# A change to a kernel

A Trainium2 kernel in Tile for eight cores. Each change is traced through the code before it is run; then its result is given, and at the end why.

## The inputs

From the reference program:

~~~python
kernel_name = 'mk_prb_d1_jaxref_r8_73f4d4'
~~~

The reference program's inputs, by name, type and shape, before any split over the cores:

~~~text
L0_attn_hidden_states: bfloat16 [32, 256, 128]
L0_attn_ln1_g: bfloat16 [128]
L0_attn_ln1_b: bfloat16 [128]
L0_attn_ln2_g: bfloat16 [128]
L0_attn_ln2_b: bfloat16 [128]
L0_attn_q_U: bfloat16 [128, 16, 48]
L0_attn_q_V: bfloat16 [16, 48, 8]
L0_attn_q_b: bfloat16 [16, 8]
L0_attn_k_U: bfloat16 [128, 16, 48]
L0_attn_k_V: bfloat16 [16, 48, 8]
L0_attn_k_b: bfloat16 [16, 8]
L0_attn_v_U: bfloat16 [128, 16, 48]
L0_attn_v_V: bfloat16 [16, 48, 8]
L0_attn_v_b: bfloat16 [16, 8]
L0_attn_out_U: bfloat16 [128, 96]
L0_attn_out_V: bfloat16 [96, 128]
L0_attn_out_b: bfloat16 [128]
L0_attn_fc1_U: bfloat16 [128, 64]
L0_attn_fc1_V: bfloat16 [64, 512]
L0_attn_fc1_b: bfloat16 [512]
L0_attn_fc2_U: bfloat16 [512, 64]
L0_attn_fc2_V: bfloat16 [64, 128]
L0_attn_fc2_b: bfloat16 [128]
L0_ffn_Wr: bfloat16 [128, 9]
L0_ffn_Wg: bfloat16 [9, 128, 352]
L0_ffn_Wu: bfloat16 [9, 128, 352]
L0_ffn_Wd: bfloat16 [9, 352, 128]
~~~

## The kernel

This version passes the check below. Parts that the changes do not touch are left out, as marked.

~~~python
import numpy as np
import ml_dtypes
import concourse.bass as bass
import concourse.tile as tile
from concourse import mybir
from concourse.kernels.custom_comms.mesh import tile_mesh_allgather_device
BF = mybir.dt.bfloat16
F32 = mybir.dt.float32
F16 = mybir.dt.float16
I32 = mybir.dt.int32
U16 = mybir.dt.uint16
U32 = mybir.dt.uint32
AF = mybir.ActivationFunctionType
ALU = mybir.AluOpType
AX = mybir.AxisListType
N_CORES = 8
NB = 4
S = 256
D = 128
T = NB * S
NT = T // 128
H, DH, R = 16, 8, 48
E, I, CAP = 9, 352, 320
NSLOT = E * CAP
NCH = NSLOT // 16
NEG = -30000.0
SHIFT = -30.0
KEYS = list(range(8)) + list(range(8, 32, 4)) + list(range(32, 256, 16))
NK0, NK1 = sum(k < 128 for k in KEYS), len(KEYS)
EPS = 1e-5
def input_shard_spec():
    return {"L0_attn_hidden_states": (("core_a", "core_b", "hbm"), None, None)}
def _pack(parts):
    offs, cols, o = {}, [], 0
    for name, a in parts:
        a = np.asarray(a, np.float32).reshape(128, -1)
        offs[name] = (o, o + a.shape[1])
        o += a.shape[1]
        cols.append(a)
    return offs, np.concatenate(cols, 1)
def _constants():
    p = np.arange(128)
    maskT = np.where(p[:, None] > p[None, :], NEG, 0.0)
    keys = np.array(KEYS)
    sub0 = np.where(keys[None, :NK0] > p[:, None], NEG, 0.0)
    sub1 = np.where(keys[None, :] > 128 + p[:, None], NEG, 0.0)
# ... lines 47 to 58 stand in the diff
        ("iota16", np.tile(np.arange(16)[None], (128, 1))),
        ("mod16", (p[:, None] % 16 == p[None, :] % 16)),
    ])
    ff = _pack([
# ... lines 63 to 68 stand in the diff
    return bf, hf, ff
def bc(ap, axis, n):
    u = ap.unsqueeze(axis)
    shape = list(u.shape)
    shape[axis] = n
    return u.broadcast_to(shape)
def kernel(tc, ins, outs):
    nc = tc.nc
    g = {k.replace("L0_attn_", "").replace("L0_ffn_", ""): v[:] for k, v in ins.items()}
    (bo, bnp), (ho, hnp), (fo, fnp) = _constants()
    cb_d = nc.inline_tensor(bnp.astype(ml_dtypes.bfloat16), name="cst_bf")
    ch_d = nc.inline_tensor(hnp.astype(np.float16), name="cst_hf")
    cf_d = nc.inline_tensor(fnp.astype(np.float32), name="cst_ff")
    from contextlib import ExitStack
# ... lines 83 to 96 stand in the diff
            else:
                nc.scalar.activation(out, in_, AF.Copy)
        x = sb("x", [128, NT, D])
        xsrc = g["hidden_states"].rearrange("b (p t) d -> p b (t d)", t=2)
        xv = x[:].rearrange("p (b t) d -> p b (t d)", t=2)
        nc.sync.dma_start(out=xv[:, 0:2], in_=xsrc[:, 0:2])
        cb = sb("cb", [128, bnp.shape[1]])
        nc.scalar.dma_start(out=cb[:], in_=cb_d[:, :])
# ... lines 105 to 140 stand in the diff
            nc.sync.dma_start(out=wg[:, e0:e0 + 3, 0:352], in_=g["Wg"][e0:e0 + 3].rearrange("e h i -> h e i"))
            nc.sync.dma_start(out=wu[:, e0:e0 + 3, 0:352], in_=g["Wu"][e0:e0 + 3].rearrange("e h i -> h e i"))
            if e0 == 0:
                nc.sync.dma_start(out=wd01[:].rearrange("p e c h -> p e (c h)"), in_=g["Wd"][:, 0:256, :].rearrange("e (p c) h -> p e (c h)", c=2))
                nc.sync.dma_start(out=wd2[:], in_=g["Wd"][:, 256:352, :].rearrange("e p h -> p e h"))
        oU = sb("oU", [128, 96]); nc.sync.dma_start(out=oU[:], in_=g["out_U"][:, :])
        oV = sb("oV", [96, 128]); nc.sync.dma_start(out=oV[:], in_=g["out_V"][:, :])
        f1U = sb("f1U", [128, 64]); nc.sync.dma_start(out=f1U[:], in_=g["fc1_U"][:, :])
        f1V = sb("f1V", [64, 512]); nc.sync.dma_start(out=f1V[:], in_=g["fc1_V"][:, :])
        f2U = sb("f2U", [128, 4, 64]); nc.sync.dma_start(out=f2U[:], in_=g["fc2_U"].rearrange("(c p) r -> p c r", p=128))
        f2V = sb("f2V", [64, 128]); nc.sync.dma_start(out=f2V[:], in_=g["fc2_V"][:, :])
        rowv = sb("rowv", [1, 6, D])
        nc.sync.dma_start(out=rowv[:, 0], in_=g["out_b"].unsqueeze(0))
        nc.sync.dma_start(out=rowv[:, 1], in_=g["fc2_b"].unsqueeze(0))
        nc.sync.dma_start(out=rowv[:, 2:6].rearrange("p a b -> p (a b)"), in_=g["fc1_b"].unsqueeze(0))
        warm = sb("warm", [128, 2], F32)
        nc.vector.memset(warm[:], 1.0)
        nc.scalar.activation(warm[:], warm[:], AF.Sqrt)
        nc.vector.memset(wg[:, :, 352:384], 0.0)
        nc.vector.memset(wu[:, :, 352:384], 0.0)
        va = sb("va", [128, NT, H, DH + 1])
# ... lines 162 to 234 stand in the diff
        M = sb("M", [128, NT, E])
        nc.vector.tensor_tensor(M[:], mask[:, :, 0], mask[:, :, 1], ALU.add)
        pps = psml([128, NT, E])
        nc.tensor.matmul(pps[:], C["tri"], M[:], start=True, stop=False)
        for k in range(1, NT):
            nc.tensor.matmul(pps[:, k:NT], C["ones"], M[:, 0:NT - k], start=False, stop=(k == NT - 1))
        posC = sb("posC", [128, NT, E], F32)
        nc.vector.tensor_tensor(posC[:], pps[:], CF["eC"].rearrange("p (t e) -> p t e", e=E), ALU.add)
        prod = sb("prod", [128, NT, 2, E], F32)
        nc.vector.tensor_tensor(prod[:], mask[:], bc(posC[:], 2, 2), ALU.mult)
        slot = sb("slot", [128, NT, 2], F32)
        nc.vector.tensor_reduce(slot[:], prod[:], AX.X, ALU.add)
        nc.vector.tensor_scalar(slot[:], slot[:], float(NSLOT - 1), None, ALU.min)
        sl_i = sb("sl_i", [128, 3, NT * 2], I32)
# ... lines 249 to 257 stand in the diff
        nc.vector.tensor_tensor(ob[:], bc(CH["iota16"], 1, NT * 2), bc(ab[:, 1], 2, 16), ALU.is_equal)
        nc.vector.tensor_tensor(ob[:].rearrange("p (t k) b -> p t (k b)", k=2), ob[:].rearrange("p (t k) b -> p t (k b)", k=2), bc(CF["tokid"], 2, 32), ALU.mult)
        oa = sb("oa", [128, NT * 2, NCH], F16)
        for i in range(NT * 2):
            nc.vector.tensor_scalar(oa[:, i], CH["iota"], ab[:, 0, i:i + 1], None, ALU.is_equal)
        tps = psml([16, NCH])
        for i in range(NT * 2):
            nc.tensor.matmul(tps[:], ob[:, i], oa[:, i], start=(i == 0), stop=(i == NT * 2 - 1))
        tok16 = sb("tok16", [16, NCH], F16)
# ... lines 267 to 324 stand in the diff
        nc.vector.tensor_copy(kc[:, :, 8:14], kTb[:, :, 8:32:4])
# ... lines 326 to 332 stand in the diff
        bst2 = sb("bst2", [128, NT, 6], F32)
        mv2 = sb("mv2", [128, NT, 2], F32)
        nmT = sb("nmT", [128, NB, 2, 128])
        for b in range(NB):
            nps = psml([128, 2, 128], BF)
            for s in range(2):
                t = 2 * b + s
                nk = (NK0, NK1)[s]
                ps = psml([128, H, nk])
                nc.tensor.matmul(ps[:], qT[:, t * 128:(t + 1) * 128], kbd[:, b, :, 0:nk], start=True, stop=False)
                nc.tensor.matmul(ps[:], ident, bc(C["sub%d" % s], 1, H), start=False, stop=True)
# ... lines 344 to 372 stand in the diff
            pv = psml([128, 2, H, DH + 1])
            for s in range(2):
                for hd in range(H):
                    gq, j = divmod(hd, 4)
                    hf, gi = divmod(gq, 2)
                    if s == 0:
                        nc.tensor.matmul(pv[:, s, hd], pts["A", hf][:, gi, j], va[:, 2 * b, hd], start=True, stop=True)
                    else:
                        nc.tensor.matmul(pv[:, s, hd], pts["B", hf][:, gi, j], va[:, 2 * b, hd], start=True, stop=False)
                        nc.tensor.matmul(pv[:, s, hd], pts["C", hf][:, gi, j], va[:, 2 * b + 1, hd], start=False, stop=True)
            nc.vector.reciprocal(rec[:, 2 * b:2 * b + 2], pv[:, :, :, DH])
            ctx = wk.tile([128, 2, H, DH], BF, name="ctx")
            nc.vector.tensor_tensor(ctx[:], pv[:, :, :, 0:DH], bc(rec[:, 2 * b:2 * b + 2], 3, DH), ALU.mult)
            ps = psml([128, 2, 128], BF)
            for s in range(2):
                nc.tensor.transpose(ps[:, s], ctx[:, s].rearrange("p h e -> p (h e)"), ident)
            cT = ctxT[:, b * S:(b + 1) * S]
            nc.vector.tensor_scalar(cT, ps[:].rearrange("p a b -> p (a b)"), PC["v_b"], None, ALU.add)
            ps = psml([128, 2, 128])
            for s in range(2):
                nc.tensor.matmul(ps[:, s], cT[:, s:S:2], Wo[:], start=True, stop=False)
                nc.tensor.matmul(ps[:, s], C["ones"][0:1, :], rowv[:, 0], start=False, stop=True)
            nc.vector.tensor_tensor(h[:, 2 * b:2 * b + 2], ps[:], xn[:, 2 * b:2 * b + 2], ALU.add)
            for t in (2 * b, 2 * b + 1):
# ... lines 397 to 425 stand in the diff
            out = sb(name, [m, k])
            cp("s", out[:], ps[:])
            return out
        oUT = tr_small("oUT", oU[:], 128, 96)
        Wo = sb("Wo", [128, 128])
        ps = psml([128, 128])
        nc.tensor.matmul(ps[:], oUT[:], oV[:], start=True, stop=True)
        cp("s", Wo[:], ps[:])
        f1UT = tr_small("f1UT", f1U[:], 128, 64)
        W1 = sb("W1", [128, 512])
        ps = psml()
        nc.tensor.matmul(ps[:], f1UT[:], f1V[:], start=True, stop=True)
        cp("s", W1[:], ps[:])
        ps = psml([64, 4, 128], BF)
        for c in range(4):
            nc.tensor.transpose(ps[:, c], f2U[:, c], ident)
        f2UT = sb("f2UT", [64, 4, 128])
        cp("s", f2UT[:], ps[:])
        ps = psml([128, 4, 128])
        for c in range(4):
            nc.tensor.matmul(ps[:, c], f2UT[:, c], f2V[:], start=True, stop=True)
        W2 = sb("W2", [128, 4, 128])
        cp("s", W2[:], ps[:])
        v2 = sb("v2", [128, NT], F32)
        rs2 = sb("rs2", [128, NT], F32)
        x2 = sb("x2", [128, NT, D])
        x2T = sb("x2T", [128, T])
        hm = sb("hm", [128, NB, 4, S])
        acc = sb("acc", [128, NT, D], F32)
        res = sb("res", [128, NT, D])
        yc = sb("yc", [128, 2052])
        for c0, c1 in ((0, 42), (42, 84), (84, 129)):
            n = min(c1 * 16, 2052) - c0 * 16
            nc.gpsimd.indirect_copy(yc[:, c0 * 16:c0 * 16 + n], yT[:], cidx[:, c0:c1], i_know_this_is_slow=True)
        odst = outs[0].rearrange("(r b) (p t) d -> p r b (t d)", r=N_CORES, t=2)
        mhalf = sb("mhalf", [128, 2], F32)
        nc.gpsimd.memset(mhalf[:], -0.5)
        def mlp(b):
            tt = slice(2 * b, 2 * b + 2)
            nc.vector.tensor_scalar(v2[:, tt], mv2[:, tt, 1], EPS, None, ALU.add)
            nc.gpsimd.tensor_tensor(rs2[:, tt], v2[:, tt], mhalf[:], ALU.pow)
            nc.gpsimd.tensor_tensor(acc[:, tt], x[:, tt], h[:, tt], ALU.add)
            for t in (2 * b, 2 * b + 1):
                nc.vector.tensor_scalar(x2[:, t], h[:, t], mv2[:, t, 0:1], rs2[:, t:t + 1], ALU.subtract, ALU.mult)
            ps = psml([128, 2, 128], BF)
            for i in range(2):
                nc.tensor.transpose(ps[:, i], x2[:, 2 * b + i], ident)
            cols = slice(b * S, b * S + S)
            nc.vector.tensor_scalar(x2T[:, cols], ps[:].rearrange("p a b -> p (a b)"), PC["ln2_g"], PC["ln2_b"], ALU.mult, ALU.add)
            p = pbig()
            for c in range(4):
                po = p[:, c // 2, (c % 2) * 256:(c % 2) * 256 + 256]
                nc.tensor.matmul(po, W1[:, c * 128:(c + 1) * 128], x2T[:, cols], start=True, stop=False)
                nc.tensor.matmul(po, rowv[:, 2 + c], C["ones"][0:1, 0:1].broadcast_to([1, 256]), start=False, stop=True)
            nc.scalar.activation(hm[:, b].rearrange("p c s -> p (c s)"), p[:].rearrange("p a b -> p (a b)"), AF.Gelu_apprx_tanh)
            mp = psml([128, 2, 128])
            for s in range(2):
                for c in range(4):
                    nc.tensor.matmul(mp[:, s], hm[:, b, c, s * 128:(s + 1) * 128], W2[:, c], start=(c == 0), stop=False)
                nc.tensor.matmul(mp[:, s], C["ones"][0:1, :], rowv[:, 1], start=False, stop=True)
            yp = psml([128, 2, 2, 128])
            for k in range(2):
                for s in range(2):
                    o0 = b * 512 + k * 256 + s * 128
                    nc.tensor.matmul(yp[:, k, s], yc[:, o0:o0 + 128], ident, start=True, stop=True)
            for s in range(2):
                t = 2 * b + s
                nc.vector.scalar_tensor_tensor(acc[:, t], yp[:, 0, s], wgt[:, 0, t:t + 1], acc[:, t], ALU.mult, ALU.add)
                nc.vector.scalar_tensor_tensor(acc[:, t], yp[:, 1, s], wgt[:, 1, t:t + 1], acc[:, t], ALU.mult, ALU.add)
            nc.vector.tensor_tensor(res[:, tt], mp[:], acc[:, tt], ALU.add)
        def send(b0, n):
            w = n * 256
            every = sb("every%d" % b0, [128, N_CORES, w])
            tile_mesh_allgather_device(tc, every[:], res[:, 2 * b0:2 * b0 + 2 * n].rearrange("p t d -> p (t d)"), "R p f -> S p R f", replica_groups=[list(range(8))])
            for q in range(n):
                (nc.sync if q else nc.scalar).dma_start(out=odst[:, :, b0 + q], in_=every[:, :, q * 256:(q + 1) * 256])
        p1 = scores(1)
        attend(0, pend)
        p2 = scores(2)
        attend(1, p1)
# ... lines 506 to 515 left out
~~~

## The check

Each version is built for the chip and then run in the instruction-level simulator with its race detector on. The run must end, and the outputs must be finite and agree with the reference within bounds. A version can fail by a data race, a semaphore race, a deadlock, NaN or inf, wrong values, a read of memory that it has not written, or a refusal by the build. The simulator fills memory that was never written with NaN and refuses most reads of bytes that still belong to an earlier tile. Tile gives a tile its slot at its first write; tiles of one tag take their slots in the order in which the code first writes them, while other ready work may be reordered; a deadlock over slots is found when the kernel is built. The race detector takes semaphore waits and drains, with what follows from them, as order. Queue order serves between TensorE's matmuls and transposes, except in the row-tile case below; on another engine it does not order a compute instruction's write after an earlier compute instruction's read, whatever the distance. It also counts as data races, when nothing orders them, two engines on one PSUM bank and 32-partition quadrant, reads included; two matmuls from different row tiles of one tiling mode into one bank and quadrant; and two Pool instructions in which different Q7 cores both read or both write the same 16 partitions, the cores being counted from each operand's start partition. A wait on an engine's compute instruction covers its earlier compute instructions. Most reads of SBUF or PSUM bytes last written under another tensor's name are refused, padding included.

## Change 1, to the kernel above

~~~diff
--- before.py
+++ after.py
@@ -47,12 +47,10 @@
     sel = (p[:, None] % 32 == np.arange(4)[None])
     tri = (p[:, None] < p[None, :])
     headmask = (p[:, None] // DH == np.arange(H)[None])
-    rows = np.arange(6)[None, :] * 128 + p[:, None]
-    vmask = (rows[:, :, None] // R == np.arange(H)[None, None])
+    vmask = (p[:, None] // 48 == np.arange(2)[None])
     bf = _pack([
-        ("ident", np.eye(128)), ("vmask", vmask), ("ones", np.ones((128, 128))),
+        ("ident", np.eye(128)), ("ones", np.ones((128, 128))),
         ("maskT", maskT), ("sub0", sub0), ("sub1", sub1), ("sel", sel), ("headmask", headmask), ("tri", tri),
-        ("strip", ((p[:, None] % 32) // DH == np.arange(4)[None])),
     ])
     hf = _pack([
         ("iota", np.tile(np.arange(NCH)[None], (128, 1))),
@@ -63,6 +61,7 @@
         ("iota9", np.tile(np.arange(E)[None], (128, 1))),
         ("eC", np.tile(np.tile(np.arange(E) * CAP, NT)[None], (128, 1))),
         ("tokid", np.arange(NT)[None] * 128 + p[:, None]),
+        ("vmask", vmask),
         ("qh", (p[:, None] // 16 == np.arange(8)[None])),
         ("strip", ((p[:, None] % 32) // DH == np.arange(4)[None])),
     ])
@@ -83,14 +82,13 @@
     with ExitStack() as st:
         sp = st.enter_context(tc.sbuf_pool(name="sb", bufs=1))
         wk = st.enter_context(tc.sbuf_pool(name="wk", bufs=3))
-        big = st.enter_context(tc.psum_pool(name="big", bufs=2))
-        sml = st.enter_context(tc.psum_pool(name="sml", bufs=4))
         def sb(name, shape, dt=BF):
             return sp.tile(shape, dt, name=name)
+        pools = {}
         def pbig():
-            return big.tile([128, 2, 512], F32, name="pb")
+            return pools["big"].tile([128, 2, 512], F32, name="pb")
         def psml(shape=(128, 512), dt=F32):
-            return sml.tile(list(shape), dt, name="ps")
+            return pools["sml"].tile(list(shape), dt, name="ps")
         def cp(eng, out, in_):
             if eng == "v":
                 nc.vector.tensor_copy(out, in_)
@@ -105,36 +103,37 @@
         nc.sync.dma_start(out=xv[:, 2:4], in_=xsrc[:, 2:4])
         C = {k: cb[:, a:b] for k, (a, b) in bo.items()}
         Us, Vs = {}, {}
-        for n, e in (("k", nc.scalar), ("q", nc.sync), ("v", nc.sync)):
+        for n in "kqv":
             Us[n] = sb(n + "U", [128, H * R])
+            Vs[n] = sb(n + "V", [96, 8, DH])
+        def load_u(n, e):
             e.dma_start(out=Us[n][:], in_=g[n + "_U"].rearrange("d h r -> d (h r)"))
-        for n in "kqv":
-            Vs[n] = sb(n + "V", [128, 6, DH])
         def load_v(n, e):
-            e.dma_start(out=Vs[n][:], in_=g[n + "_V"].rearrange("h r e -> (h r) e").rearrange("(c p) e -> p c e", p=128))
-        wr = sb("wr", [128, E])
-        nc.gpsimd.dma_start(out=wr[:], in_=g["Wr"][:, :])
-        load_v("k", nc.gpsimd)
-        load_v("q", nc.gpsimd)
+            e.dma_start(out=Vs[n][:], in_=g[n + "_V"].rearrange("(c z) r e -> (z r) c e", z=2))
+        load_u("k", nc.sync)
+        load_v("k", nc.scalar)
+        load_u("q", nc.sync)
+        load_v("q", nc.scalar)
+        load_u("v", nc.sync)
         load_v("v", nc.sync)
+        wr = sb("wr", [128, E + 1])
+        nc.gpsimd.memset(wr[:, E:E + 1], 1.0)
+        nc.gpsimd.dma_start(out=wr[:, 0:E], in_=g["Wr"][:, :])
+        colv = sb("colv", [128, 12])
+        pcols = ["ln1_g", "ln1_b", "k_b", "q_b", "v_b", "ln2_g", "ln2_b"]
         cf = sb("cf", [128, fnp.shape[1]], F32)
-        nc.gpsimd.dma_start(out=cf[:], in_=cf_d[:, :])
         CF = {k: cf[:, a:b] for k, (a, b) in fo.items()}
+        for o, n in enumerate(pcols):
+            if o == 2:
+                nc.gpsimd.dma_start(out=cf[:], in_=cf_d[:, :])
+            src = g[n]
+            if len(src.shape) == 2:
+                src = src.rearrange("h e -> (h e)")
+            with nc.allow_non_contiguous_dma(reason="small per-partition vectors"):
+                nc.gpsimd.dma_start(out=colv[:, o:o + 1], in_=src.unsqueeze(1))
         ch = sb("ch", [128, hnp.shape[1]], F16)
         nc.sync.dma_start(out=ch[:], in_=ch_d[:, :])
         CH = {k: ch[:, a:b] for k, (a, b) in ho.items()}
-        colv = sb("colv", [128, 12])
-        pcols = [("ln1_g", 1), ("ln1_b", 1), ("k_b", 1), ("q_b", 1), ("v_b", 1), ("ln2_g", 1), ("ln2_b", 1)]
-        o = 0
-        pc = {}
-        for n, w in pcols:
-            src = g[n]
-            if len(src.shape) == 2:
-                src = src.rearrange("h e -> (h e)")
-            pc[n] = (o, o + w)
-            with nc.allow_non_contiguous_dma(reason="small per-partition vectors"):
-                nc.gpsimd.dma_start(out=colv[:, o:o + w], in_=src.rearrange("(c p) -> p c", p=128))
-            o += w
         wg = sb("wg", [128, E, 384]); wu = sb("wu", [128, E, 384])
         wd01 = sb("wd01", [128, E, 2, 128]); wd2 = sb("wd2", [96, E, 128])
         for e0 in (0, 3, 6):
@@ -162,73 +161,91 @@
         nc.vector.memset(va[:, :, :, DH:DH + 1], 1.0)
         negm = sb("negm", [128, NT, 4, 32])
         nc.vector.memset(negm[:], 0.0)
+        colf = sb("colf", [128, 12], F32)
+        PC = {n: colf[:, i:i + 1] for i, n in enumerate(pcols + ["q_bs"])}
+        ident = C["ident"]
+        start = ExitStack()
+        pools["sml"] = start.enter_context(tc.psum_pool(name="start", bufs=8))
+        def seq(ap, t0):
+            return ap[:, t0 * 128:(t0 + 4) * 128].rearrange("p (b s t) -> p b t s", b=2, t=2)
+        def transposed(src):
+            ps = psml([128, NT, 128], BF)
+            for t in range(NT):
+                nc.tensor.transpose(ps[:, t], src[:, t], ident)
+            return ps
+        xT = sb("xT", [128, T])
+        ps = transposed(x)
+        for t0 in (0, 4):
+            cp("s", xT[:, t0 * 128:(t0 + 4) * 128], ps[:, t0:t0 + 4].rearrange("p a b -> p (a b)"))
+        lps = psml([128, NT + 1, E + 1])
+        nc.tensor.matmul(lps[:, NT], C["ones"], wr[:], start=True, stop=True)
+        for t in range(NT):
+            nc.tensor.matmul(lps[:, t], xT[:, t * 128:(t + 1) * 128], wr[:], start=True, stop=True)
         bst = sb("bst", [128, NT, 6], F32)
         mv = sb("mv", [128, NT, 2], F32)
         vv = sb("vv", [128, 2, NT], F32)
         rr = sb("rr", [128, 2, NT], F32)
         xn = sb("xn", [128, NT, D])
         xs = sb("xs", [128, NT, D])
-        mean, var = mv[:, :, 0], mv[:, :, 1]
-        r0, r1 = rr[:, 0], rr[:, 1]
+        r0 = rr[:, 0]
         for t0 in (0, 4):
             tt = slice(t0, t0 + 4)
             for t in range(t0, t0 + 4):
                 nc.vector.bn_stats(bst[:, t], x[:, t])
+            for t in range(t0, t0 + 4):
                 nc.vector.bn_aggr(mv[:, t], bst[:, t])
             nc.vector.tensor_scalar(vv[:, 0, tt], mv[:, tt, 1], EPS, None, ALU.add)
             nc.vector.tensor_scalar(vv[:, 1, tt], mv[:, tt, 1], 1.0 + EPS, EPS * EPS, ALU.mult, ALU.add)
             nc.scalar.activation(vv[:, :, tt], vv[:, :, tt], AF.Sqrt)
+        xnT = sb("xnT", [128, T])
+        yT = sb("yT", [128, NSLOT])
+        nc.vector.tensor_copy(colf[:, 0:2], colv[:, 0:2])
+        UT, Vb, W = {}, {}, {}
+        for n in "kqv":
+            Vb[n] = sb(n + "Vb", [96, 8, 2, DH])
+            for z in range(2):
+                nc.gpsimd.tensor_scalar(Vb[n][:, :, z], Vs[n][:], CF["vmask"][0:96, z:z + 1], None, ALU.mult)
+            if n == "k":
+                nc.gpsimd.tensor_copy(colf[:, 2:7], colv[:, 2:7])
+                nc.gpsimd.tensor_scalar(colf[:, 7:8], colv[:, 3:4], 1.0 / np.sqrt(DH), None, ALU.mult)
+        for t in range(NT):
+            nc.gpsimd.tensor_scalar(xn[:, t], x[:, t], mv[:, t, 0:1], rr[:, 0, t:t + 1], ALU.subtract, ALU.mult)
+        def merge_weight(n):
+            ps = psml([96, 8, 128], BF)
+            for c in range(8):
+                nc.tensor.transpose(ps[:, c], Us[n][:, c * 96:(c + 1) * 96], ident)
+            UT[n] = sb(n + "UT", [96, 8, 128])
+            cp("s", UT[n][:], ps[:])
+            ps = psml([128, 8, 16])
+            for c in range(8):
+                nc.tensor.matmul(ps[:, c], UT[n][:, c], Vb[n][:, c].rearrange("p z e -> p (z e)"), start=True, stop=True)
+            W[n] = sb("W" + n, [128, 128])
+            nc.scalar.activation(W[n][:], ps[:].rearrange("p c e -> p (c e)"), AF.Copy, scale=1.0 / np.sqrt(DH) if n == "q" else 1.0)
+        merge_weight("k")
+        merge_weight("q")
+        for t0 in (0, 4):
+            tt = slice(t0, t0 + 4)
             nc.vector.reciprocal(rr[:, :, tt], vv[:, :, tt])
             for t in range(t0, t0 + 4):
                 nc.vector.tensor_scalar(xs[:, t], x[:, t], mv[:, t, 0:1], rr[:, 1, t:t + 1], ALU.subtract, ALU.mult)
-        colf = sb("colf", [128, 12], F32)
-        nc.gpsimd.tensor_copy(colf[:, 0:o], colv[:, 0:o])
-        nc.gpsimd.tensor_scalar(colf[:, o:o + 1], colf[:, pc["q_b"][0]:pc["q_b"][1]], 1.0 / np.sqrt(DH), None, ALU.mult)
-        pc["q_bs"] = (o, o + 1)
-        PC = {n: colf[:, a:b] for n, (a, b) in pc.items()}
-        xnT = sb("xnT", [128, T])
-        yT = sb("yT", [128, NSLOT])
-        ident = C["ident"]
-        def transpose_into(src_tiles, consume, n=4):
-            for t0 in range(0, len(src_tiles), n):
-                ps = psml([128, n, 128], BF)
-                for i in range(n):
-                    nc.tensor.transpose(ps[:, i], src_tiles[t0 + i], ident)
-                consume(t0, ps)
-        def seq(ap, t0):
-            return ap[:, t0 * 128:(t0 + 4) * 128].rearrange("p (b s t) -> p b t s", b=2, t=2)
-        def tiles(ps):
-            return ps[:].rearrange("p (b t) s -> p b t s", t=2)
-        xT = sb("xT", [128, T])
-        transpose_into([x[:, t] for t in range(NT)], lambda t0, ps: cp("s", xT[:, t0 * 128:(t0 + 4) * 128], ps[:].rearrange("p a b -> p (a b)")))
         x1T = sb("x1T", [128, T])
-        transpose_into([xs[:, t] for t in range(NT)], lambda t0, ps: nc.scalar.activation(
-            seq(x1T, t0), tiles(ps), AF.Identity, scale=PC["ln1_g"], bias=PC["ln1_b"]))
-        lps = psml([128, 81])
-        for t in range(NT):
-            nc.tensor.matmul(lps[:, t * 9:t * 9 + 9], xT[:, t * 128:(t + 1) * 128], wr[:], start=True, stop=True)
-        nc.tensor.matmul(lps[:, 72:81], C["ones"], wr[:], start=True, stop=True)
+        ps = transposed(xs)
+        for t0 in (0, 4):
+            nc.scalar.activation(seq(x1T, t0), ps[:, t0:t0 + 4].rearrange("p (b t) s -> p b t s", t=2), AF.Identity, scale=PC["ln1_g"], bias=PC["ln1_b"])
         csum = sb("csum", [128, E], F32)
-        nc.vector.tensor_copy(csum[:], lps[:, 72:81])
+        nc.vector.tensor_scalar(csum[:], lps[:, NT, 0:E], 1.0 / D, None, ALU.mult)
+        xsum = sb("xsum", [128, NT], F32)
+        nc.vector.tensor_copy(xsum[:], lps[:, 0:NT, E])
         mcs = sb("mcs", [128, NT, E], F32)
-        nc.vector.tensor_tensor(mcs[:], bc(mean, 2, E), bc(csum[:], 1, NT), ALU.mult)
+        nc.vector.tensor_tensor(mcs[:], bc(xsum[:], 2, E), bc(csum[:], 1, NT), ALU.mult)
         lg = sb("lg", [128, NT, E], F32)
-        nc.vector.tensor_tensor(lg[:], lps[:, 0:72].rearrange("p (t e) -> p t e", e=E), mcs[:], ALU.subtract)
+        nc.vector.tensor_tensor(lg[:], lps[:, 0:NT, 0:E], mcs[:], ALU.subtract)
         mx = sb("mx", [128, NT, 8], F32)
         mi = sb("mi", [128, NT, 8], U32)
         for t in range(NT):
             nc.vector.max(mx[:, t], lg[:, t])
+        for t in range(NT):
             nc.vector.max_index(mi[:, t], mx[:, t], lg[:, t])
-        dl = sb("dl", [128, NT], F32)
-        nc.vector.tensor_tensor(dl[:], mx[:, :, 1], mx[:, :, 0], ALU.subtract)
-        nc.vector.tensor_tensor(dl[:], dl[:], r0, ALU.mult)
-        ex = sb("ex", [128, NT], F32)
-        nc.scalar.activation(ex[:], dl[:], AF.Exp)
-        wgt = sb("wgt", [128, 2, NT], F32)
-        den = sb("den", [128, NT], F32)
-        nc.vector.tensor_scalar(den[:], ex[:], 1.0, None, ALU.add)
-        nc.vector.reciprocal(wgt[:, 0], den[:])
-        nc.vector.tensor_tensor(wgt[:, 1], ex[:], wgt[:, 0], ALU.mult)
         mask = sb("mask", [128, NT, 2, E], F32)
         for k in range(2):
             nc.vector.tensor_tensor(mask[:, :, k], bc(CF["iota9"], 1, NT), bc(mi[:, :, k], 2, E), ALU.is_equal)
@@ -249,9 +266,6 @@
         nc.vector.tensor_copy(sl_i[:, 0], slot[:].rearrange("p t k -> p (t k)"))
         nc.vector.tensor_scalar(sl_i[:, 1], sl_i[:, 0], 4, None, ALU.logical_shift_right)
         nc.vector.tensor_scalar(sl_i[:, 2], sl_i[:, 0], 15, None, ALU.bitwise_and)
-        for t in range(NT):
-            nc.vector.tensor_scalar(xn[:, t], x[:, t], mv[:, t, 0:1], rr[:, 0, t:t + 1], ALU.subtract, ALU.mult)
-        transpose_into([xn[:, t] for t in range(NT)], lambda t0, ps: cp("s", xnT[:, t0 * 128:(t0 + 4) * 128], ps[:].rearrange("p a b -> p (a b)")))
         ab = sb("ab", [128, 2, NT * 2], F32)
         nc.vector.tensor_copy(ab[:], sl_i[:, 1:3])
         ob = sb("ob", [128, NT * 2, 16], F16)
@@ -267,58 +281,25 @@
         nc.vector.tensor_copy(tok16[:], tps[:])
         tps = psml([128, NCH])
         nc.tensor.matmul(tps[:], CH["mod16"][0:16, :], tok16[:], start=True, stop=True)
+        ps = transposed(xn)
+        for t0 in (0, 4):
+            cp("s", xnT[:, t0 * 128:(t0 + 4) * 128], ps[:, t0:t0 + 4].rearrange("p a b -> p (a b)"))
         gidx = sb("gidx", [128, NCH], U16)
         nc.vector.tensor_copy(gidx[:], tps[:])
         xg = sb("xg", [128, NSLOT])
         GW = 3 * CAP
         for k in range(3):
             nc.gpsimd.indirect_copy(xg[:, k * GW:(k + 1) * GW], xnT[:], gidx[:, k * GW // 16:(k + 1) * GW // 16], i_know_this_is_slow=True)
-        srhs = sb("srhs", [128, 2, 2, NT, 8], F16)
-        for k in range(2):
-            for w in range(2):
-                nc.vector.scalar_tensor_tensor(
-                    srhs[:, w, k], bc(ab[:, w].rearrange("p (t k) -> p t k", k=2)[:, :, k], 2, 8),
-                    16.0 if w == 0 else 1.0, bc(CF["qh"], 1, NT), ALU.mult, ALU.mult)
-        sps = psml([128, 128])
-        for w in range(2):
-            nc.tensor.matmul(sps[:], CH["mod16"], srhs[:, w].rearrange("p k t q -> p (k t q)"), start=(w == 0), stop=(w == 1))
-        cidx = sb("cidx", [128, 129], U16)
-        nc.gpsimd.memset(cidx[:, 128:129], 0)
-        for k in range(2):
-            nc.vector.tensor_copy(cidx[:, 0:128].rearrange("p (b k c) -> p k b c", b=NB, k=2)[:, k], sps[:].rearrange("p (k b c) -> p k b c", k=2, b=NB)[:, k])
-        W = {}
-        for n in "qkv":
-            ut = sb(n + "UT", [128, 6, 128])
-            for c0, nn in ((0, 4), (4, 2)):
-                ps = psml([128, nn, 128], BF)
-                for i in range(nn):
-                    nc.tensor.transpose(ps[:, i], Us[n][:, (c0 + i) * 128:(c0 + i + 1) * 128], ident)
-                cp("s" if n != "k" else "v", ut[:, c0:c0 + nn], ps[:])
-            vbd = sb(n + "Vbd", [128, 6, H, DH])
-            vm = C["vmask"].rearrange("p (c h) -> p c h", c=6)
-            nc.gpsimd.tensor_tensor(vbd[:], bc(Vs[n][:], 2, H), bc(vm, 3, DH), ALU.mult)
-            ps = psml([128, 128])
-            for c in range(6):
-                nc.tensor.matmul(ps[:], ut[:, c], vbd[:, c].rearrange("p h e -> p (h e)"), start=(c == 0), stop=(c == 5))
-            W[n] = sb("W" + n, [128, 128])
-            cp("s", W[n][:], ps[:])
-        def proj(w):
-            p = pbig()
+        def proj(w, out, bias):
             for hh in range(2):
-                nc.tensor.matmul(p[:, hh], w[:], x1T[:, hh * 512:(hh + 1) * 512], start=True, stop=True)
-            return p[:].rearrange("p a b -> p (a b)")
+                cols = slice(hh * 512, hh * 512 + 512)
+                p = psml()
+                nc.tensor.matmul(p[:], w[:], x1T[:, cols], start=True, stop=True)
+                nc.scalar.activation(out[:, cols], p[:], AF.Identity, bias=bias)
         kT = sb("kT", [128, T])
-        nc.scalar.activation(kT[:], proj(W["k"]), AF.Identity, bias=PC["k_b"])
+        proj(W["k"], kT, PC["k_b"])
         qT = sb("qT", [128, T])
-        nc.scalar.activation(qT[:], proj(W["q"]), AF.Identity, scale=1.0 / np.sqrt(DH), bias=PC["q_bs"])
-        qj = sb("qj", [128, 4, T])
-        for j in range(4):
-            nc.vector.tensor_scalar(qj[:, j], qT[:], CF["strip"][:, j:j + 1], None, ALU.mult)
-        for t0 in (0, 4):
-            ps = psml([128, 4, H, DH])
-            for i in range(4):
-                nc.tensor.matmul(ps[:, i].rearrange("p h e -> p (h e)"), x1T[:, (t0 + i) * 128:(t0 + i + 1) * 128], W["v"][:], start=True, stop=True)
-            nc.scalar.activation(va[:, t0:t0 + 4, :, 0:DH], ps[:], AF.Copy)
+        proj(W["q"], qT, PC["q_bs"])
         kc = sb("kc", [128, NB, NK1])
         kTb = kT[:].rearrange("p (b s) -> p b s", b=NB)
         nc.vector.tensor_copy(kc[:, :, 0:8], kTb[:, :, 0:8])
@@ -326,7 +307,7 @@
         nc.vector.tensor_copy(kc[:, :, 14:28], kTb[:, :, 32:256:16])
         kbd = sb("kbd", [128, NB, H, NK1])
         for b in range(NB):
-            nc.gpsimd.tensor_tensor(kbd[:, b], bc(C["headmask"], 2, NK1), bc(kc[:, b], 1, H), ALU.mult)
+            (nc.vector if b == 0 else nc.gpsimd).tensor_tensor(kbd[:, b], bc(C["headmask"], 2, NK1), bc(kc[:, b], 1, H), ALU.mult)
         h = sb("h", [128, NT, D], F32)
         rec = sb("rec", [128, NT, H], F32)
         ctxT = sb("ctxT", [128, T])
@@ -344,29 +325,64 @@
                 nc.vector.tensor_reduce(negm[:, t, :, 0:4], ps[:].rearrange("p (g j) k -> p g j k", g=4), AX.X, ALU.max, negate=True)
                 nc.tensor.transpose(nps[:, s], negm[:, t].rearrange("p g j -> p (g j)"), ident)
             cp("v", nmT[:, b], nps[:])
+        qj = sb("qj", [128, 4, T])
+        for j in range(4):
+            nc.vector.tensor_scalar(qj[:, j], qT[:], CF["strip"][:, j:j + 1], None, ALU.mult)
+        merge_weight("v")
+        for t0 in (0, 4):
+            ps = psml([128, 4, H, DH])
+            for i in range(4):
+                nc.tensor.matmul(ps[:, i].rearrange("p h e -> p (h e)"), x1T[:, (t0 + i) * 128:(t0 + i + 1) * 128], W["v"][:], start=True, stop=True)
+            nc.scalar.activation(va[:, t0:t0 + 4, :, 0:DH], ps[:], AF.Copy)
+        dl = sb("dl", [128, NT], F32)
+        nc.vector.tensor_tensor(dl[:], mx[:, :, 1], mx[:, :, 0], ALU.subtract)
+        nc.vector.tensor_tensor(dl[:], dl[:], r0, ALU.mult)
+        ex = sb("ex", [128, NT], F32)
+        nc.scalar.activation(ex[:], dl[:], AF.Exp)
+        wgt = sb("wgt", [128, 2, NT], F32)
+        den = sb("den", [128, NT], F32)
+        nc.vector.tensor_scalar(den[:], ex[:], 1.0, None, ALU.add)
+        nc.vector.reciprocal(wgt[:, 0], den[:])
+        nc.vector.tensor_tensor(wgt[:, 1], ex[:], wgt[:, 0], ALU.mult)
+        srhs = sb("srhs", [128, 2, 2, NT, 8], F16)
+        for k in range(2):
+            for w in range(2):
+                nc.vector.scalar_tensor_tensor(
+                    srhs[:, w, k], bc(ab[:, w].rearrange("p (t k) -> p t k", k=2)[:, :, k], 2, 8),
+                    16.0 if w == 0 else 1.0, bc(CF["qh"], 1, NT), ALU.mult, ALU.mult)
+        sps = psml([128, 128])
+        for w in range(2):
+            nc.tensor.matmul(sps[:], CH["mod16"], srhs[:, w].rearrange("p k t q -> p (k t q)"), start=(w == 0), stop=(w == 1))
+        cidx = sb("cidx", [128, 129], U16)
+        nc.gpsimd.memset(cidx[:, 128:129], 0)
+        for k in range(2):
+            nc.vector.tensor_copy(cidx[:, 0:128].rearrange("p (b k c) -> p k b c", b=NB, k=2)[:, k], sps[:].rearrange("p (k b c) -> p k b c", k=2, b=NB)[:, k])
+        start.close()
+        pools["big"] = st.enter_context(tc.psum_pool(name="big", bufs=3))
+        pools["sml"] = st.enter_context(tc.psum_pool(name="sml", bufs=2))
         def scores(b):
             pts = {}
             for blk, (tb, sbk) in (("A", (0, 0)), ("B", (0, 1)), ("C", (1, 1))):
                 diag = tb == sbk
                 ks = b * S + tb * 128
                 qs = b * S + sbk * 128
+                p = [pbig(), pbig()]
+                if diag:
+                    for gq in range(4):
+                        nc.tensor.matmul(p[gq // 2][:, gq % 2], ident, bc(C["maskT"], 1, 4), start=True, stop=False)
+                for j in range(4):
+                    for gq in range(4):
+                        g32 = gq * 32
+                        nc.tensor.matmul(p[gq // 2][:, gq % 2, j * 128:(j + 1) * 128], kT[g32:g32 + 32, ks:ks + 128], qj[g32:g32 + 32, j, qs:qs + 128],
+                                         start=(not diag and j == 0), stop=False)
+                for j in range(4):
+                    for gq in range(4):
+                        g32 = gq * 32
+                        nc.tensor.matmul(p[gq // 2][:, gq % 2, j * 128:(j + 1) * 128], C["sel"][g32:g32 + 32, j:j + 1].broadcast_to([32, 128]), nmT[g32:g32 + 32, b, sbk],
+                                         start=False, stop=(j == 3))
                 for hf in range(2):
-                    p = pbig()
-                    if diag:
-                        for gi in range(2):
-                            nc.tensor.matmul(p[:, gi], ident, bc(C["maskT"], 1, 4), start=True, stop=False)
-                    for j in range(4):
-                        for gi in range(2):
-                            g32 = (2 * hf + gi) * 32
-                            nc.tensor.matmul(p[:, gi, j * 128:(j + 1) * 128], kT[g32:g32 + 32, ks:ks + 128], qj[g32:g32 + 32, j, qs:qs + 128],
-                                             start=(not diag and j == 0), stop=False)
-                    for j in range(4):
-                        for gi in range(2):
-                            g32 = (2 * hf + gi) * 32
-                            nc.tensor.matmul(p[:, gi, j * 128:(j + 1) * 128], C["sel"][g32:g32 + 32, j:j + 1].broadcast_to([32, 128]), nmT[g32:g32 + 32, b, sbk],
-                                             start=False, stop=(j == 3))
                     pt = wk.tile([128, 2, 4, 128], BF, name="pt%s%d" % (blk, hf), bufs=2)
-                    nc.scalar.activation(pt[:].rearrange("p a j s -> p (a j s)"), p[:].rearrange("p a s -> p (a s)"), AF.Exp, bias=SHIFT)
+                    nc.scalar.activation(pt[:].rearrange("p a j s -> p (a j s)"), p[hf][:].rearrange("p a s -> p (a s)"), AF.Exp, bias=SHIFT)
                     pts[blk, hf] = pt
             return pts
         def attend(b, pts):
@@ -397,29 +413,24 @@
                 nc.vector.bn_stats(bst2[:, t], h[:, t])
                 nc.vector.bn_aggr(mv2[:, t], bst2[:, t])
         pend = scores(0)
+        HC = CAP // 2
         for e in range(E):
-            rhs = xg[:, e * CAP:(e + 1) * CAP]
-            gp = pbig()
-            for c in range(2):
-                nc.tensor.matmul(gp[:, c, 0:CAP], wg[:, e, c:256:2], rhs, start=True, stop=True)
-            up = pbig()
-            for c in range(2):
-                nc.tensor.matmul(up[:, c, 0:CAP], wu[:, e, c:256:2], rhs, start=True, stop=True)
-            sg = wk.tile([128, 3, CAP], BF, name="sg")
-            hid = wk.tile([128, 3, CAP], BF, name="hid")
-            nc.scalar.activation(sg[:, 0:2], gp[:, :, 0:CAP], AF.Silu)
-            nc.vector.tensor_tensor(hid[:, 0:2], up[:, :, 0:CAP], sg[:, 0:2], ALU.mult)
-            g2 = psml()
-            nc.tensor.matmul(g2[:, 0:CAP], wg[:, e, 256:384], rhs, start=True, stop=True)
-            u2 = psml()
-            nc.tensor.matmul(u2[:, 0:CAP], wu[:, e, 256:384], rhs, start=True, stop=True)
-            nc.scalar.activation(sg[:, 2], g2[:, 0:CAP], AF.Silu)
-            nc.vector.tensor_tensor(hid[:, 2], u2[:, 0:CAP], sg[:, 2], ALU.mult)
+            gp, up = pbig(), pbig()
+            for w, p in ((wg, gp), (wu, up)):
+                for c in range(3):
+                    for hh in range(2):
+                        rhs = xg[:, e * CAP + hh * HC:e * CAP + (hh + 1) * HC]
+                        nc.tensor.matmul(p[:, hh, c * HC:(c + 1) * HC], w[:, e, 256:384] if c == 2 else w[:, e, c:256:2], rhs, start=True, stop=True)
+            sg = wk.tile([128, 2, 3 * HC], BF, name="sg")
+            hid = wk.tile([128, 2, 3 * HC], BF, name="hid")
+            nc.scalar.activation(sg[:], gp[:, :, 0:3 * HC], AF.Silu)
+            nc.vector.tensor_tensor(hid[:], up[:, :, 0:3 * HC], sg[:], ALU.mult)
             yp = psml()
-            nc.tensor.matmul(yp[:, 0:CAP], wd01[:, e, 0], hid[:, 0], start=True, stop=False)
-            nc.tensor.matmul(yp[:, 0:CAP], wd01[:, e, 1], hid[:, 1], start=False, stop=False)
-            nc.tensor.matmul(yp[:, 0:CAP], wd2[:, e], hid[0:96, 2], start=False, stop=True)
-            cp("s" if e % 2 else "v", yT[:, e * CAP:(e + 1) * CAP], yp[:, 0:CAP])
+            for hh in range(2):
+                for c in range(3):
+                    k, wd = (96, wd2[:, e]) if c == 2 else (128, wd01[:, e, c])
+                    nc.tensor.matmul(yp[:, hh * HC:(hh + 1) * HC], wd, hid[0:k, hh, c * HC:(c + 1) * HC], start=(c == 0), stop=(c == 2))
+            cp("s", yT[:, e * CAP:(e + 1) * CAP], yp[:, 0:CAP])
         def tr_small(name, src, k, m):
             ps = psml([m, k], BF)
             nc.tensor.transpose(ps[:], src, ident)
~~~

### Trace

1. The hunks in order.
 - Constants: `vmask` becomes `(p // 48 == arange(2))` and moves from the bf16 pack to the fp32 pack; bf16 `strip` goes.
 - Pools: `big`(2) and `sml`(4) become a `pools` dictionary.
 - Loads: `Vs` becomes [96, 8, 8], `wr` gains a tenth column, `colv` takes single-column DMAs, `cf` is loaded between them.
 - Start section: PSUM pool `start` with 8 buffers; `transposed`, `lps` [128, 9, 10], `colf`, `Vb`, `merge_weight`; `xn` moves to Pool and earlier; `reciprocal(rr...)` moves later; `xsum` replaces the mean.
 - Routing: the `wgt`, `srhs`, `cidx`, `qj` and value blocks move down; `xnT` is filled after the second `tps`.
 - `kbd` for b = 0 goes to the Vector engine.
 - `start.close()`, then `big`(3) and `sml`(2). `scores` holds two `pb` tiles.
 - Expert loop: CAP 320 is split into halves of 160.

2. Constants. `CF["vmask"]` is 128×2; rows 0–47 select z = 0, 48–95 select z = 1, and only `[0:96, z:z + 1]` is read. `C["vmask"]` has no printed reader left, and the printed `strip` reader is `CF["strip"]`. Closed.

3. Does the V load match the U chunks? `"(c z) r e -> (z r) c e"` with z = 2: the steps are z 384, r 8, and 48·8 = 384, so (z r) is one dim of 96 at step 8. Partition z·48 + r of chunk c is head 2c + z. `Us[n][:, c * 96:(c + 1) * 96]` has the same order. For c = 0, `Vb[:, 0]` puts head 0 in columns 0–7 and head 1 in 8–15; for c = 7, heads 14 and 15 land in columns 112–127. W is right. The q scale moved from the projection into W, and `q_bs` is still scaled, from `colv[:, 3:4]`, which is `q_b` in `pcols`. Closed.

4. `wr` and `lps`. The memset writes column 9 and the DMA writes 0:9, so all ten are written. `lps` is 90 fp32 = 360 bytes, in one bank. Each matmul is a complete group; the Trainium skill's PSUM page says that a `first_mm` clears bits, not data, so earlier columns survive. `xsum · csum / D` equals mean · csum. Closed.

5. PSUM totals. `start` uses 8 one-bank slots; its largest tiles are 8·128·2 = 2048 bytes, exactly a bank. Later, 3·2 + 2 = 8 banks. Both fit. After `start.close()` only SBUF results (`nmT`, `cidx` and `va` among them) are carried on. Closed.

6. Statistics. Who writes `rr`, and when? The first loop over t0 = 0, 4 writes `bst`, `mv`, `vv`, and ends with `nc.scalar.activation(vv[:, :, tt], vv[:, :, tt], AF.Sqrt)`. It no longer holds a reciprocal. `rr = sb("rr", [128, 2, NT], F32)` only names the tile.

7. The next reader is
 `nc.gpsimd.tensor_scalar(xn[:, t], x[:, t], mv[:, t, 0:1], rr[:, 0, t:t + 1], ALU.subtract, ALU.mult)`
 for t = 0 to 7, placed after the `Vb` loop. For t = 0 it needs `rr[:, 0, 0:1]`, for t = 3 column 3, for t = 7 column 7. Then come `def merge_weight`, `merge_weight("k")`, `merge_weight("q")`, and only afterwards `nc.vector.reciprocal(rr[:, :, tt], vv[:, :, tt])`. Could another line write `rr` first? `r0 = rr[:, 0]` is a view; `merge_weight` touches `Us`, `UT`, `Vb`, `W` and PSUM. No printed line does.

8. Could the scheduler put the reciprocal ahead of the Pool reads? Dependencies follow the order in which instructions are traced. The eight reads come first and the reciprocal second, so the edge is write-after-read: the reciprocal must wait for the reads. Nothing gives the reads a producer. The engines differ, but that does not help, since the semaphore that is generated holds the Vector engine back. On every schedule the reads meet an `rr` with no written bytes; the tile has not even had the first write that gives it a slot.

9. What would follow if the read went through? 1/std would be NaN fill; `xn` feeds `xnT`, `xg` and, through `xn[:, 2 * b:2 * b + 2]`, `h`. The fault is the unwritten read itself, before any output. The slot question could make it show at build time instead, but the cause is the same.

10. The `xs` reads of `rr[:, 1, t:t + 1]` follow the reciprocal in the same loop, and the `r0` read in `dl` comes later still. Those close.

11. `colf`. Columns 0:2 are written by the Vector copy, 2:7 and 7:8 by Pool, all ahead of `PC["ln1_g"]`, `PC["k_b"]` and `PC["q_bs"]` being read. Closed.

12. `scores`: do row tiles share a bank? gq = 0..3 go to `p[0][:, 0]`, `p[0][:, 1]`, `p[1][:, 0]`, `p[1][:, 1]`, four banks for four row strips. On each bank the first matmul carries start: the mask when diagonal, j = 0 otherwise; later columns overwrite on clear bits, and the `sel` matmuls add. Two of three `pb` slots are held at a time. Closed.

13. Experts. 3·160 = 480 columns fit in a 512-column bank. For hh = 1, c = 2 the output is columns 320–479 of the second bank, and `hid[0:96, ...]` meets `wd2` of 96 rows. `yp` finishes hh = 0 before hh = 1 clears bits. e = 8 reads `xg` up to 9·320 = 2880 = NSLOT. Closed.

14. `mlp` under two `ps` slots: the transpose tile is freed by `x2T`, then `mp` and `yp` take the two slots and both end at the `res` add. The callers in the omitted tail are not judged.

15. Weighing: layouts, banks and groups hold. One fault is certain on every schedule: the Pool `xn` loop reads `rr` ahead of the only lines that write it. The forecast is a refused read of memory never written; NaN, or a build stop over the tile without a slot, are the less likely ways for it to appear.

Verdict before the run: it reads memory that it has not written, or goes out of bounds (chance of passing: 4 in 100).

### Result

The version read memory that it had not written, or went out of bounds.

~~~text
concourse.bass_interp.WorkerFailure: Worker process crashed during simulation: 1 (exit code 1), 2 (exit code 1), 3 (exit code 1), 4 (exit code 1), 5 (exit code 1), 6 (exit code 1), 7 (exit code 1), 8 (exit code 1)
Worker 1 raised RuntimeError: Attempt to read data for sbuf tensor rr_198 (id: 37) accessed memory that's uninitialized
(The other workers' errors are in this exception's `raised`, and on stderr.)
~~~

## Trying a fix

Steps 6 to 8 found this fault: worker 1 names the sbuf tensor `rr_198`, the tile `rr`, which the Pool `xn` loop reads before the only `reciprocal(rr[:, :, tt], ...)`. A repair has to put that write after `AF.Sqrt` and before the reads.

~~~diff
--- before.py
+++ after.py
@@ -198,4 +198,5 @@
             nc.vector.tensor_scalar(vv[:, 1, tt], mv[:, tt, 1], 1.0 + EPS, EPS * EPS, ALU.mult, ALU.add)
             nc.scalar.activation(vv[:, :, tt], vv[:, :, tt], AF.Sqrt)
+            nc.vector.reciprocal(rr[:, :, tt], vv[:, :, tt])
         xnT = sb("xnT", [128, T])
         yT = sb("yT", [128, NSLOT])
@@ -225,6 +226,4 @@
         merge_weight("q")
         for t0 in (0, 4):
-            tt = slice(t0, t0 + 4)
-            nc.vector.reciprocal(rr[:, :, tt], vv[:, :, tt])
             for t in range(t0, t0 + 4):
                 nc.vector.tensor_scalar(xs[:, t], x[:, t], mv[:, t, 0:1], rr[:, 1, t:t + 1], ALU.subtract, ALU.mult)
~~~

The two passes of the first loop write columns 0 to 3 and 4 to 7 of both rows of `rr` before Pool reads row 0, so `xn` gains a producer for every column; `xs` and `r0` still come later. No tile, slot or bank is added, and no cycle arises from `vv` to `rr`. The remaining risk is a second fault, in the PSUM pools or in the left-out tail, that the crash hid. That weighs little. Chance of passing: 88 in 100.

The patched version passed the check.

The run confirms that `rr` without a producer was the only fault that this check stops at; the patched version was not run on a chip. The patch cures it: the reads now wait for a real write. It gives up only the later place of the reciprocals, after `merge_weight("q")`; in code order each Vector reciprocal now stands right behind its half's `AF.Sqrt`, which runs on the Scalar engine and for which it waits. Moving the Pool `xn` loop below the later reciprocals would also mend it.

## Why change 1 failed

The deciding rule is the check's: most reads of memory that was never written are refused, this Pool `tensor_scalar` read of `rr` among them, and a write that comes later in code order cannot supply an earlier read. Before the change, both reciprocals stood in the statistics loop, above the `xn` loop.

A chip would be harmed: `xn` would be scaled by whatever bytes `rr` held instead of 1/std, and `xn` feeds the gathered rows and the residual `h`.

The trace in hindsight. Steps 6 to 8 decided it, and they hold. Two steps are false in part. Step 14 says that `mp` and `yp` "both end at the `res` add", but that add reads only `mp`; the last readers of `yp` are the `scalar_tensor_tensor` lines before it. Step 12 says "Two of three `pb` slots are held at a time", but `scores` allots a pair per block while the previous pair's Exp may still be reading, so all three slots can be in use; its four-bank split stands. Its "later columns overwrite on clear bits" holds for block B only: on the diagonal blocks the mask matmul has already set the bits of all 512 columns, so the score columns add to the mask, as intended. Recounts hold: 360 bytes for `lps`, 2048 for the largest `start` tile, 8 banks, 480 columns, 2880 slots. The first result settles the doubt in step 9: the program was built and the simulator refused the read. The patched version keeps the layouts of steps 3, 12 and 13, so they pass in the simulator. Step 14 left the callers in the omitted tail unjudged.

To carry over. When a change moves a producer later or a consumer earlier, look up for each moved read the first line that writes those bytes and check that it stands above the read in code order.
